# A change to a kernel

A Trainium2 kernel in raw Bass. Each change is traced through the code before it is run; then its result is given, and at the end why.

## The inputs

From the reference program:

~~~python
kernel_name = 'mk_early_fusion_d1_tok_img768_r4_2d7279'
~~~

The reference program's inputs, by name, type and shape:

~~~text
x: float32 [32, 3, 224, 224]
txt: float32 [32, 77, 192]
L0_tok_W: float32 [192, 768]
L0_tok_b: float32 [192]
L0_ffn_fc1_w: float32 [768, 192]
L0_ffn_fc1_b: float32 [768]
L0_ffn_fc2_w: float32 [192, 768]
L0_ffn_fc2_b: float32 [192]
L0_ffn_gate_pair: float32 [6, 2, 192]
L0_ffn_atom_in_w: float32 [5, 768, 192]
L0_ffn_atom_in_b: float32 [5, 768]
L0_ffn_atom_out_w: float32 [5, 192, 768]
L0_ffn_atom_out_b: float32 [5, 192]
L0_ffn_balance_bias: float32 [6, 2]
~~~

## The kernel

This version passes the check below. Parts that the changes do not touch are left out, as marked.

~~~python
from contextlib import ExitStack
import concourse.bass as bass
import concourse.mybir as mybir
ALU = mybir.AluOpType
ACT = mybir.ActivationFunctionType
AX = mybir.AxisListType
F32 = mybir.dt.float32
F16 = mybir.dt.float16
U32 = mybir.dt.uint32
ABSMAX = bass.bass_isa.ReduceOp.absmax
NB = 32
D = 192
NI = 196
S = 273
PD = 768
KP = PD // 128
HID = 768
# ... lines 18 to 24 stand in the diff
NC = -(-NB // GC)
PCL = (NB - (NC - 1) * GC) * MC
ONE, HI, HI2, LO2, LO1, VW = 1, 2, 194, 258, 322, 450
FLO2, FLO1, FW = 192, 256, 384
SCALE = D ** -0.5
SHIFT = 15 * 0.6931471805599453 - D ** 0.5
MASKED = -30000.0
TOP = 2.0 ** 14
COLS_A, COLS_B = S, S - 128
PCOL_B, PCOL_C, PCOLS = COLS_A, COLS_A + COLS_B, COLS_A + COLS_B + MC
LOOPED = NB - 10
LN_SLOT = LOOPED + 2
WARM_UP = 24
N_STEP = NB * 2 // 4
PAIRS = [(0, 3), (0, 4), (1, 3), (1, 4), (2, 3), (2, 4)]
def atom_tokens(a):
    return (2 * a, 1, 2, 0) if a < 3 else (a - 3, 2, 3, 1)
def valid(n, last):
# ... lines 43 to 52 stand in the diff
        def sb(name, shape, dt, within=ctx):
            return within.enter_context(nc.sbuf_tensor(name, shape, dt))
        def sem(name):
            return ctx.enter_context(nc.semaphore(name))
        bank = [ctx.enter_context(nc.psum_tensor(f"bank{b}", [128, 512], F32)) for b in range(8)]
        h = sb("h", [128, 2 * NB, D], F32)
        hc = sb("hc", [PC, NC, D], F32)
        b2_sb = sb("b2_sb", [128, D], F32)
        ident = sb("ident", [128, 128], F16)
        ident32 = sb("ident32", [128, 128], F32)
        w1hi = sb("w1hi", [128, 2, HID], F16)
        w1lo = sb("w1lo", [128, 2, HID], F16)
        w2hi = sb("w2hi", [128, KH, D], F16)
        w2lo = sb("w2lo", [128, KH, D], F16)
        b1_sb = sb("b1_sb", [128, KH], F32)
        peak = sb("peak", [128, 3], F32)
        peaks = sb("peaks", [128, 4], F32)
        pow2 = sb("pow2", [128, 4], F32)
        up = sb("up", [128, 4], F32)
        down = sb("down", [128, 4], F32)
        shift = sb("shift", [128, 1], F32)
        eps = sb("eps", [128, 8], F32)
        half_neg = sb("half_neg", [128, 8], F32)
        x2 = sb("x2", [128, 2, 4, D], F32)
        v2 = sb("v2", [128, 2, 4, FW], F16)
        xt2 = sb("xt2", [128, 2, 3, 512], F16)
        st2 = sb("st2", [128, 4, 6], F32)
        mv2 = sb("mv2", [128, 4, 2], F32)
# ... lines 81 to 93 stand in the diff
        ct = sb("ct", [128, 4, NC * PC], F16, actx)
        x32 = sb("x32", [128, 2, 2, D], F32, actx)
        p32 = sb("p32", [128, 2, PCOLS], F32, actx)
        phi = sb("phi", [128, 2, PCOLS], F16, actx)
        plo = sb("plo", [128, 2, PCOLS], F16, actx)
        xc32 = sb("xc32", [PC, NC, D], F32, actx)
        vcp = sb("vcp", [PC, NC, VW], F16, actx)
        ac = sb("ac", [MC, 2, D], F32, actx)
        st = sb("st", [128, 2, 6], F32, actx)
        mv = sb("mv", [128, 2, 2], F32, actx)
        ve = sb("ve", [128, 2], F32, actx)
        rstd = sb("rstd", [128, 2], F32, actx)
        stc = sb("stc", [PC, NC, 6], F32, actx)
        mvc = sb("mvc", [PC, NC, 2], F32, actx)
        vec = sb("vec", [PC, NC], F32, actx)
        rstdc = sb("rstdc", [PC, NC], F32, actx)
        rden = sb("rden", [128, 3], F32, actx)
        actx.close()
        bctx = ctx.enter_context(ExitStack())
        g32 = sb("g32", [128, 3, 512], F32, bctx)
        ghi = sb("ghi", [128, 2, KH, 512], F16, bctx)
        glo = sb("glo", [128, 2, KH, 512], F16, bctx)
        acp = sb("acp", [PC, NC, D], F32, bctx)
# ... lines 117 to 123 left out
        xcls = sb("xcls", [96, 2, D], F32, bctx)
        gw_sb = sb("gw_sb", [96, 2, 2, D], F32, bctx)
        gb_sb = sb("gb_sb", [96, 2, 2], F32, bctx)
        scr = sb("scr", [96, D], F32, bctx)
        dots = sb("dots", [96, 2, 5], F32, bctx)
        sq = sb("sq", [96, 2, 3], F32, bctx)
        rn = sb("rn", [96, 2, 3], F32, bctx)
        lg = sb("lg", [96, 2, 8], F32, bctx)
        stk = sb("stk", [96, 2, 6], F32, bctx)
        mvk = sb("mvk", [96, 2, 2], F32, bctx)
        xct1 = sb("xct1", [128, NCLS, NB], F32, bctx)
        xct2 = sb("xct2", [64, NCLS, NB], F32, bctx)
# ... lines 136 to 144 stand in the diff
        ps_f1 = [bank[2], bank[6], bank[7]]
# ... lines 146 to 152 stand in the diff
        ld_vc = [sem(f"ld_vc{b}") for b in range(4)]
        st_split = sem("st_split")
        st_ac = [sem(f"st_ac{b}") for b in range(2)]
        ld_acp = sem("ld_acp")
        st_cls = sem("st_cls")
        ld_ain = sem("ld_ain")
# ... lines 159 to 165 stand in the diff
        c_stat = sem("c_stat")
        c_mv = sem("c_mv")
        c_ve = sem("c_ve")
        c_rstd = sem("c_rstd")
        c_norm = sem("c_norm")
        c_hi = sem("c_hi")
        c_split = sem("c_split")
        c_turned = sem("c_turned")
        c_kept = sem("c_kept")
        w_peak = sem("w_peak")
        w_peaks = sem("w_peaks")
        w_pow = sem("w_pow")
        w_split = sem("w_split")
        warmed = sem("warmed")
        toka_done = sem("toka_done")
        tokb_done = sem("tokb_done")
        ha_ready = sem("ha_ready")
        hb_ready = sem("hb_ready")
# ... lines 184 to 232 left out
        last_step = N_STEP + 2
        def schedule(eng, slot, step, slot_stages=None, step_stages=None):
# ... lines 235 to 255 left out
            with eng.Fori(0, (N_STEP - 10) // 2) as t:
                for c in range(8, 10):
                    step(t, c)
            for s in range(N_STEP - 2, last_step + 1):
                one_step(s)
        def early(s):
            return isinstance(s, int) and s < 3
        def tiles(s):
            if isinstance(s, int) and s >= N_STEP:
                return (4, PC) if s == N_STEP else (1, PCL)
            return 4, 128
        def sums(s, k):
            return ps_ct if isinstance(s, int) and s == N_STEP + 1 else ps_f2[k // 2]
        def rows(s, k):
            if isinstance(s, int) and s >= N_STEP:
                return hc[0:tiles(s)[1], 4 * (s - N_STEP) + k, :]
            return h[:, s * 4 + k, :]
        def rows_all(s):
            n, m = tiles(s)
            if isinstance(s, int) and s >= N_STEP:
                return hc[0:m, 4 * (s - N_STEP):4 * (s - N_STEP) + n, :]
            return h[:, bass.ds(s * 4, 4), :]
        def tiles_before(s):
            return s * 4 if not isinstance(s, int) or s <= N_STEP + 1 else 4 * (N_STEP + 1) + 1
        def pairs_before(s):
            return s * 2 if not isinstance(s, int) or s <= N_STEP + 1 else 2 * (N_STEP + 1) + 1
        block = ctx.enter_context(nc.Block())
# ... lines 283 to 302 stand in the diff
            eng.dma_start(w1st[:, :, :], fc1).then_inc(ld_ffn, 16)
            eng.dma_start(w2st[:, :, :], fc2).then_inc(ld_ffn, 16)
            eng.dma_start(b1_sb[:, :], b1).then_inc(ld_ffn, 16)
            eng.dma_start(b2_sb[:, :], b2).then_inc(ld_ffn, 16)
# ... lines 307 to 314 stand in the diff
                    if after(i, 1):
# ... lines 316 to 322 stand in the diff
                eng.wait_ge(st_cls, 16 * NB)
                for j in range(2):
                    eng.dma_start(hcls[:, j, :],
                                  rows_cls[3 * j:3 * j + 3].rearrange("n b d -> (n b) d")).then_inc(ld_hcls, 16)
                eng.dma_start(gw_sb[:, :, :, :], gatew).then_inc(ld_gate, 16)
                eng.dma_start(gb_sb[:, :, :], gateb).then_inc(ld_gate, 16)
                for dst, src in ((ain1_sb[:, :, :], ain1), (ain2_sb[:, :, :], ain2), (abin_sb[:, :, :], abin)):
                    eng.dma_start(dst, src).then_inc(ld_ain, 16)
                for dst, src in ((aout_sb[:, :, :, :], aout), (about1_sb[:, :], about1), (about2_sb[:, :], about2)):
                    eng.dma_start(dst, src).then_inc(ld_aout, 16)
                for b in range(2):
                    eng.wait_ge(st_ac[b], 16 * NB // 2)
                eng.dma_start(acp[:, 0:NC - 1, :],
                              attn_c[0:(NC - 1) * PC, :].rearrange("(c p) d -> p c d", p=PC)).then_inc(ld_acp, 16)
                eng.dma_start(acp[0:PCL, NC - 1, :], attn_c[(NC - 1) * PC:NB * MC, :]).then_inc(ld_acp, 16)
            def step(t, c):
                s = t * 2 + c
                if valid(s - 1, last_step):
                    n, m = tiles(s - 1)
                    eng.wait_ge(y_ready, tiles_before(s - 1) + n)
                    if isinstance(s, int) and s - 1 >= N_STEP:
                        g = 4 * (s - 1 - N_STEP)
                        dst = out_c[0:m, g:g + n, :]
                    else:
                        dst = out_ab[s - 1]
                    eng.dma_start(dst, rows_all(s - 1)).then_inc(st_out, 16)
            def class_out():
                eng.wait_ge(k_out, 4)
                eng.dma_start(out_cls, hcls[:, :, :]).then_inc(st_out, 16)
            schedule(eng, slot, step, {NB - 1: load_classes}, {N_STEP - 1: class_out})
            eng.wait_ge(st_out, 16 * (last_step + 1))
        @block.tensor
        def _(eng):
            eng.wait_ge(masks_ready, 1)
            for _ in range(WARM_UP):
# ... lines 358 to 381 stand in the diff
                    return
# ... lines 383 to 389 stand in the diff
                    for k, src in enumerate(split_columns(v[:, b, a, :])):
                        mm = eng.transpose(ps_t[a][:, k, :], src, ident[:, :])
                mm.then_inc(t_done, 1)
            def split_columns(r):
                return r[:, HI:HI + 128], r[:, LO1:LO1 + 128], r[:, HI2:HI2 + 128], r[:, HI + 128:HI2 + 64]
            def product(out, b, t0, t1, s0, s1):
                X = xt[:, b]
                eng.matmul(out, X[:, 0, t0:t1], X[:, 0, s0:s1], start=True, stop=False)
                eng.matmul(out, X[:, 0, t0:t1], X[:, 1, s0:s1], start=False, stop=False)
                eng.matmul(out, X[:, 1, t0:t1], X[:, 0, s0:s1], start=False, stop=False)
                eng.matmul(out, X[:, 3, t0:t1], X[:, 2, s0:s1], start=False, stop=False)
                eng.matmul(out, X[64:128, 2, t0:t1], X[64:128, 3, s0:s1], start=False, stop=False)
            def scores(t, c):
                n, b = t * 4 + c, c % 2
                if not valid(n, NB):
                    return
# ... lines 406 to 418 stand in the diff
                n, b, pb = t * 4 + c, c % 4, c % 2
                if not valid(n, NB):
                    return
                eng.wait_ge(p_exp, 4 * (n + 1))
                eng.wait_ge(p_lo, 2 * (n + 1))
                eng.wait_ge(ld_vc[b], (t + (c // 4 + 1)) * 16)
                if after(n, 1):
                    eng.wait_ge(attn_added, 3 * n)
                blocks = ((128, 0), (128, PCOL_B - 128), (MC, PCOL_C - 256))
                for q, (s0, s1, out) in enumerate(((0, 128, ps_o[:, 0:D + 1]), (128, 256, ps_o[:, D + 1:2 * D + 2]),
                                                   (256, S, ps_oc[0:MC, 0:D + 1]))):
                    for r in range(q + 1):
                        m, col = blocks[r]
                        row = vc[:, b, :] if r == 2 else v[:, b, r, :]
                        hi, lo = phi[0:m, pb, col + s0:col + s1], plo[0:m, pb, col + s0:col + s1]
                        eng.matmul(out, hi, row[:, ONE:HI2], start=(r == 0), stop=False)
                        eng.matmul(out, lo, row[:, ONE:HI2], start=False, stop=False)
                        eng.matmul(out[:, 129:D + 1], hi, row[:, LO2:LO1], start=False, stop=False)
                        mm = eng.matmul(out[:, 1:129], hi, row[:, LO1:VW], start=False, stop=(r == q))
                mm.then_inc(pv_done, 1)
            def turn_c():
                eng.wait_ge(masks_ready, 3)
# ... lines 441 to 453 stand in the diff
            def turn2(t, c):
                s, b = t * 2 + c, c % 2
                if not valid(s, last_step):
                    return
                n, m = tiles(s)
                eng.wait_ge(v2hi_ready, s + 1)
                eng.wait_ge(v2lo_ready, 2 * (s + 1))
                if isinstance(s, int) and s == 0:
                    eng.wait_ge(ha_ready, NB)
                    eng.wait_ge(hb_ready, NB)
                if after(s, 1):
                    eng.wait_ge(xt2_ready, pairs_before(s))
                for k in range(n):
                    for j, src in enumerate((v2[0:m, b, k, 0:128], v2[0:m, b, k, FLO1:FW], v2[0:m, b, k, 128:FLO1])):
                        mm = eng.transpose(ps_t2[k // 2][:, k % 2, j, 0:m], src, ident[0:m, 0:m])
                    if k % 2 or k == n - 1:
                        mm.then_inc(t2_done, 1)
            def fc1_products(t, c):
                s, b = t * 2 + c, c % 2
                if not valid(s, last_step):
# ... lines 474 to 477 left out
                if isinstance(s, int) and s == 0:
# ... lines 479 to 481 left out
                for q in range(KH):
                    if after(s, 1) or q >= 3:
                        eng.wait_ge(gelu_done, s * KH + (q - 2))
                    if isinstance(s, int) and s in (4, 5) and q < 3:
                        eng.wait_ge(k_gelu, 3 * ((4, 5, 6) if s == 4 else (10, 8, 9))[q])
                    out = ps_f1[q % 3][:, 0:N]
                    w = slice(128 * q, 128 * q + 128)
# ... lines 489 to 494 left out
            def fc2_products(t, c):
                s, b = t * 2 + c, c % 2
                if not valid(s, last_step):
# ... lines 498 to 501 left out
                if isinstance(s, int) and s == 0:
                    eng.wait_ge(attn_added, 3 * NB)
                if after(s, 1) and not (isinstance(s, int) and s == N_STEP + 1):
                    eng.wait_ge(y_ready, tiles_before(s))
                for k in range(n):
                    out = sums(s, k)[0:m, D * (k % 2):D * (k % 2) + D]
                    for q in range(KH):
# ... lines 509 to 511 left out
                        mm = eng.matmul(out, lo, w2hi[:, q, :], start=False, stop=(q == KH - 1))
                    if k % 2 or k == n - 1:
                        mm.then_inc(f2_done, 1)
# ... lines 515 to 518 left out
            def turn_classes():
                eng.wait_ge(k_xcls, 2)
                for j in range(2):
                    w = slice(96 * j, 96 * j + 96)
                    eng.transpose(ps_ct[:, w], xcls[:, j, 0:128], ident32[0:96, 0:96])
                    mm = eng.transpose(ps_ct[0:64, 192 + 96 * j:288 + 96 * j], xcls[:, j, 128:D],
                                       ident32[0:96, 0:96])
                mm.then_inc(k_turned, 1)
            def class_hidden(first, last):
# ... lines 528 to 531 left out
                for a in range(first, last):
                    n0, dn, n, _ = atom_tokens(a)
                    for q in range(KH):
# ... lines 535 to 538 left out
                        w = slice(128 * q, 128 * q + 128)
                        eng.matmul(out, ain1_sb[:, a, w], xct1[:, n0:n0 + dn * (n - 1) + 1:dn, :],
                                   start=True, stop=False)
                        mm = eng.matmul(out, ain2_sb[:, a, w], xct2[:, n0:n0 + dn * (n - 1) + 1:dn, :],
                                        start=False, stop=True)
                        if q % 3 == 2:
                            mm.then_inc(k_hid, 1)
            def class_outputs(half):
                if half == 0:
# ... lines 548 to 551 left out
                m, d0 = ((64, 128), (128, 0))[half]
                out = ps_ct[0:m, 0:384].rearrange("p (r n b) -> p r n b", r=2, n=NCLS)
                for a in range(NATOM):
                    n0, dn, n, r = atom_tokens(a)
                    for q in range(KH):
                        mm = eng.matmul(out[:, 1 - r, n0:n0 + dn * (n - 1) + 1:dn, :],
# ... lines 558 to 560 left out
                    mm.then_inc(k_cand, 1)
            def class_back(j):
# ... lines 563 to 566 left out
                for r in range(2):
                    out = ps_ct[0:96, D * r:D * r + D]
                    eng.transpose(out[:, 0:128], cand1[:, r, 3 * j:3 * j + 3, :], ident32[:, :])
                    mm = eng.transpose(out[:, 128:D], cand2[:, r, 3 * j:3 * j + 3, :], ident32[0:64, 0:64])
                mm.then_inc(k_back, 1)
            schedule(eng, slot, step, None,
                     {2: turn_classes, 3: lambda: class_hidden(0, 3), 4: lambda: class_hidden(3, NATOM),
                      5: lambda: class_outputs(0), 6: lambda: class_outputs(1), 7: lambda: class_back(0),
                      N_STEP - 2: lambda: class_back(1),
                      N_STEP: lambda: eng.wait_ge(k_out, 4)})
        @block.scalar
        def _(eng):
            eng.wait_ge(c_norm, NC)
            eng.copy(vcp[:, :, HI:HI2], xc32[:, :, :]).then_inc(c_hi, 1)
            eng.copy(vcp[:, :, HI2:LO2], xc32[:, :, 128:D]).then_inc(c_hi, 1)
            def keep_columns_b(t, c):
                n, b = t * 4 + c, c % 2
                if not valid(n, NB):
                    return
                eng.wait_ge(t_done, n + 1)
                if after(n, 2):
                    eng.wait_ge(qk_done, n - 1)
                eng.copy(xt[:, b, :, 128:256], ps_t[1][:, :, :]).then_inc(xt_ready, 1)
            def exponents(t, c):
                n, b = t * 4 + c, c % 2
                if valid(n, NB):
                    eng.wait_ge(qk_done, n + 1)
                    if after(n, 2):
                        eng.wait_ge(p_lo, 2 * (n - 1))
                        eng.wait_ge(pv_done, n - 1)
                    for dst in (p32, phi):
                        for m, c0, c1 in ((128, 0, PCOL_C), (MC, PCOL_C, PCOLS)):
                            eng.activation(dst[0:m, b, c0:c1], ps_s[0:m, c0:c1], ACT.Exp, bias=shift[0:m, 0:1],
                                           scale=SCALE).then_inc(p_exp, 1)
            def high_parts(t, c):
                n, b = t * 4 + c, c % 4
                if valid(n, NB):
                    eng.wait_ge(x32_ready, 2 * (n + 1))
                    if after(n, 4):
# ... lines 606 to 616 left out
            def high_rows(n, b):
                k, m = tiles(n)
                eng.wait_ge(x2_ready, tiles_before(n) + k)
                if after(n, 2):
                    eng.wait_ge(t2_done, pairs_before(n - 1))
                eng.copy(v2[0:m, b, 0:k, 0:D], x2[0:m, b, 0:k, :]).then_inc(v2hi_ready, 1)
            def gelu(t, c, q):
# ... lines 624 to 626 left out
                if after(s, 1) or q >= 3:
# ... lines 628 to 630 left out
            def gelu_hi(t, c, q):
# ... lines 632 to 634 left out
                if q == 0 and after(s, 2):
# ... lines 636 to 638 left out
            def step(t, c):
                s = t * 2 + c
                if valid(s, last_step):
# ... lines 642 to 647 left out
                if valid(n, last_step) and not early(n):
# ... lines 649 to 660 left out
            def class_outputs(half):
                eng.wait_ge(ld_aout, 16 * 3)
                m, dst, bias = ((64, cand2, about2_sb), (128, cand1, about1_sb))[half]
                src = ps_ct[0:m, 0:384].rearrange("p (r n b) -> p r n b", r=2, n=NCLS)
                for a in range(NATOM):
                    n0, dn, n, r = atom_tokens(a)
                    eng.wait_ge(k_cand, NATOM * (half + 1))
# ... lines 668 to 670 left out
                if half == 0:
                    eng.wait_ge(k_abs, 2)
                    eng.activation(lg[:, :, 3], lg[:, :, 2], ACT.Tanh, scale=0.5).then_inc(k_tanh, 1)
            schedule(eng, slot, step,
                     {1: high_weights, LN_SLOT + 1: lambda: high_rows(0, 0), LN_SLOT + 3: lambda: high_rows(1, 1),
                      LN_SLOT + 6: lambda: high_rows(2, 0)},
                     {3: lambda: class_hidden(0, 3), 4: lambda: class_hidden(3, NATOM),
                      5: lambda: class_outputs(0), 6: lambda: class_outputs(1)})
        @block.gpsimd
        def _(eng):
            eng.memset(half_neg[:, :], -0.5).then_inc(const_ready, 1)
            eng.memset(eps[:, :], EPS).then_inc(const_ready, 1)
            eng.memset(shift[:, :], SHIFT).then_inc(const_ready, 1)
# ... lines 684 to 700 stand in the diff
            eng.tensor_tensor(rstdc[:, :], vec[:, :], half_neg[0:PC, 0:NC], ALU.pow).then_inc(c_rstd, 1)
            def slot(t, c):
                n, b = t * 4 + (c + 1), (c + 1) % 2
                if valid(n, NB):
                    if isinstance(n, int) and n == 0:
                        eng.wait_ge(c_kept, NC)
                    if after(n, 2):
                        eng.wait_ge(qk_done, n - 1)
                    eng.tensor_copy(xt[:, b, :, 256:S], ct[:, :, bass.ds(n * MC, MC)]).then_inc(xtc_ready, 1)
                n, b = t * 4 + (c + 2), (c + 2) % 4
                if valid(n, NB):
                    eng.wait_ge(mv_ready, 2 * (n + 1))
                    eng.tensor_tensor(ve[:, :], mv[:, :, 1], eps[:, 0:2], ALU.add).then_inc(ve_ready, 1)
# ... lines 714 to 723 left out
            def scale_rows(n):
                k, m = tiles(n)
                eng.wait_ge(mv2_ready, tiles_before(n) + k)
                eng.tensor_tensor(ve2[0:m, 0:k], mv2[0:m, 0:k, 1], eps[0:m, 0:k], ALU.add).then_inc(ve2_ready, 1)
# ... lines 728 to 736 left out
            def bias_rows(n):
                k, m = tiles(n)
                if isinstance(n, int) and n <= 3:
                    eng.wait_ge(st_cls, 16 * (2 * n + 2 if early(n) else NB))
                r = rows_all(n)
                eng.tensor_tensor(r, r, b2_sb[0:m, :].unsqueeze(1).to_broadcast([m, k, D]),
                                  ALU.add).then_inc(h2b_ready, 1)
            def step(t, c):
                n = t * 2 + (c + 2)
                if valid(n, last_step) and not early(n):
# ... lines 747 to 756 left out
            def class_scale():
                eng.wait_ge(k_dve, 4)
                eng.tensor_tensor(lg[:, :, 0], mvk[:, :, 1], eps[0:96, 0:2], ALU.add).then_inc(k_ve, 1)
                eng.wait_ge(k_ve, 1)
                eng.tensor_tensor(lg[:, :, 1], lg[:, :, 0], half_neg[0:96, 0:2], ALU.pow).then_inc(k_rstd, 1)
            def class_norms():
                eng.wait_ge(k_gates, 1)
                eng.tensor_tensor(rn[:, :, :], sq[:, :, :],
                                  half_neg[0:96, 0:6].rearrange("p (a b) -> p a b", a=2), ALU.pow).then_inc(k_rn, 1)
            schedule(eng, slot, step,
                     {0: weight_peaks,
                      LN_SLOT: lambda: scale_and_bias(0), LN_SLOT + 1: lambda: low_rows(0, 0),
                      LN_SLOT + 2: lambda: scale_and_bias(1), LN_SLOT + 3: lambda: low_rows(1, 1),
                      LN_SLOT + 4: lambda: scale_and_bias(2), LN_SLOT + 6: last_low_rows},
# ... lines 771 to 776 stand in the diff
            for g in range(NC):
                eng.wait_ge(c_stat, g + 1)
                eng.bn_aggr(mvc[:, g, :], stc[:, g, :]).then_inc(c_mv, 1)
            eng.wait_ge(c_rstd, 1)
            for g in range(NC):
                eng.tensor_scalar(xc32[:, g, :], hc[:, g, :], mvc[:, g, 0:1], rstdc[:, g:g + 1],
                                  ALU.subtract, ALU.mult).then_inc(c_norm, 1)
            def split_rows_c():
                eng.wait_ge(c_hi, 2)
                eng.tensor_tensor(vcp[:, :, LO1:VW], xc32[:, :, 0:128], vcp[:, :, HI:HI + 128],
                                  ALU.subtract).then_inc(c_split, 1)
                eng.tensor_tensor(vcp[:, :, LO2:LO1], xc32[:, :, 128:D], vcp[:, :, HI2:LO2],
                                  ALU.subtract).then_inc(c_split, 1)
            def keep_c():
                for g in range(NC):
                    eng.wait_ge(c_turned, g + 1)
                    eng.tensor_copy(ct[:, :, PC * g:PC * g + PC], ps_tc[g][:, :, 0:PC]).then_inc(c_kept, 1)
            def low_probs(t, c):
                n, b = t * 4 + c, c % 2
                if not valid(n, NB):
                    return
                eng.wait_ge(p_exp, 4 * (n + 1))
                if after(n, 2):
                    eng.wait_ge(pv_done, n - 1)
                for m, c0, c1 in ((128, 0, PCOL_C), (MC, PCOL_C, PCOLS)):
# ... lines 802 to 820 stand in the diff
                if valid(t * 4 + c, NB):
                    eng.bn_aggr(mv[:, half, :], st[:, half, :]).then_inc(mv_ready, 1)
            def statistics_there(t, c, half):
                n = t * 4 + c
                if valid(n, NB):
                    eng.wait_ge(stat_done, n * 2 + (half + 1))
            def keep_columns(t, c):
                n, b = t * 4 + c, c % 2
                if not valid(n, NB):
                    return
                eng.wait_ge(t_done, n + 1)
                if after(n, 2):
                    eng.wait_ge(qk_done, n - 1)
                eng.tensor_copy(xt[:, b, :, 0:128], ps_t[0][:, :, :]).then_inc(xt_ready, 1)
            def normalise(t, c):
                n, b = t * 4 + c, c % 2
                if not valid(n, NB):
# ... lines 838 to 840 left out
                if after(n, 2):
                    eng.wait_ge(vlo_ready, 2 * (n - 1))
                for a in range(2):
                    eng.tensor_scalar(x32[:, b, a, :], hs[:, c % 4, a, :], mv[:, a, 0:1], rstd[:, a:a + 1],
                                      ALU.subtract, ALU.mult).then_inc(x32_ready, 1)
            def denominators(t, c):
                n = t * 4 + c
                if not valid(n, NB):
# ... lines 849 to 852 left out
            def add_attention(t, c):
                n, b = t * 4 + c, c % 2
                if not valid(n, NB):
                    return
                eng.wait_ge(rden_ready, 2 * (n + 1))
                for a in range(2):
                    eng.scalar_tensor_tensor(h[:, n * 2 + a, :], ps_o[:, (D + 1) * a + 1:(D + 1) * (a + 1)],
                                             rden[:, a:a + 1], hs[:, c % 4, a, :],
                                             ALU.mult, ALU.add).then_inc(attn_added, 1)
                if after(n, 2):
# ... lines 863 to 865 left out
            def slot(t, c):
                if not (isinstance(t, int) and c == NB - 1):
# ... lines 868 to 870 left out
                if isinstance(t, int) and c == -1:
# ... lines 872 to 879 left out
                if isinstance(t, int) and c == -2:
# ... lines 881 to 884 left out
                if isinstance(t, int) and c == NB - 2:
# ... lines 886 to 891 left out
            def weight_scales():
                eng.wait_ge(w_peaks, 1)
                eng.scalar_tensor_tensor(peaks[:, 3:4], peaks[:, 0:1], float(D), peaks[:, 1:2],
                                         ALU.mult, ALU.add).then_inc(w_pow, 1)
# ... lines 896 to 911 left out
            def statistics(s):
                n, m = tiles(s)
                if isinstance(s, int) and s == N_STEP:
                    eng.wait_ge(ld_acp, 32)
                    eng.tensor_tensor(hc[:, 0:NC - 1, :], hc[:, 0:NC - 1, :], acp[:, 0:NC - 1, :],
                                      ALU.add).then_inc(hc_ready, 1)
                    eng.tensor_tensor(hc[0:PCL, NC - 1, :], hc[0:PCL, NC - 1, :], acp[0:PCL, NC - 1, :],
                                      ALU.add).then_inc(hc_ready, 1)
                    eng.wait_ge(hc_ready, 2)
                if isinstance(s, int) and s <= 3:
# ... lines 922 to 929 left out
            def normalise2(s, b):
# ... lines 931 to 933 left out
                if after(s, 2):
# ... lines 935 to 938 left out
            def keep_columns2(t, c):
                s, b = t * 2 + c, c % 2
                if not valid(s, last_step):
                    return
                n, m = tiles(s)
                if after(s, 2):
# ... lines 945 to 950 left out
            def low_gelu(t, c, q):
                s = t * 2 + c
                if not valid(s, last_step):
# ... lines 954 to 956 left out
                if q == 0 and after(s, 2):
# ... lines 958 to 960 left out
            def outputs(t, c):
                s = t * 2 + c
                if not valid(s, last_step):
# ... lines 964 to 966 left out
                for k in range(n):
                    if k % 2 == 0:
                        eng.wait_ge(f2_done, pairs_before(s) + (k // 2 + 1))
                    eng.scalar_tensor_tensor(rows(s, k), sums(s, k)[0:m, D * (k % 2):D * (k % 2) + D],
                                             down[0:m, 1:2], rows(s, k), ALU.mult, ALU.add).then_inc(y_ready, 1)
            def step(t, c):
                n = t * 2 + (c + 2)
                coming = valid(n, last_step) and not early(n)
# ... lines 975 to 1003 left out
            def class_dots(j):
# ... lines 1005 to 1007 left out
                for k, (a, b) in enumerate(((xr, w0), (xr, w1), (xr, xr), (w0, w0), (w1, w1))):
                    eng.wait_ge(k_dve, 4 + 5 * j + k)
                    eng.tensor_tensor_reduce(scr[:, :], a, b, 1.0, 0.0, ALU.mult, ALU.add,
# ... lines 1011 to 1015 left out
            def class_gates():
# ... lines 1017 to 1025 left out
                eng.tensor_tensor(lg[:, :, 6], lg[:, :, 4], lg[:, :, 5], ALU.add).then_inc(k_dve, 1)
# ... lines 1027 to 1029 left out
            def class_weights():
                eng.wait_ge(k_abs, 2)
                eng.wait_ge(k_tanh, 1)
                eng.tensor_scalar(lg[:, :, 4], lg[:, :, 3], 0.5, 0.5, ALU.mult, ALU.add).then_inc(k_dve, 1)
# ... lines 1034 to 1039 left out
            def class_sum(j):
                eng.wait_ge(k_back, j + 1)
                for r in range(2):
                    if r:
                        eng.wait_ge(k_out, 2 * j + 1)
                    eng.scalar_tensor_tensor(hcls[:, j, :], ps_ct[0:96, D * r:D * r + D], lg[:, j, 6 - r:7 - r],
                                             hcls[:, j, :], ALU.mult, ALU.add).then_inc(k_out, 1)
# ... lines 1047 to 1052 left out
            schedule(eng, slot, step,
                     {0: weight_maxima, 1: weight_scales, LOOPED: lambda: low_weights(0),
                      LOOPED + 1: lambda: low_weights(1),
                      LN_SLOT: lambda: moments(0), LN_SLOT + 1: lambda: normalise2(0, 0),
                      LN_SLOT + 2: lambda: moments(1), LN_SLOT + 3: lambda: normalise2(1, 1),
                      LN_SLOT + 4: lambda: moments(2), LN_SLOT + 5: lambda: normalise2(2, 0)},
                     {1: class_rows, 2: columns_and_dots, 3: class_squares, 4: class_gates, 7: class_weights,
                      N_STEP - 2: lambda: class_sum(1)})
_OUT_AB = (N_STEP, 128, 4, D)
_OUT_C = (PC, NC, D)
_OUT_CLS = (96, 2, D)
def kernel(**inputs):
    import numpy as np
    import concourse.bacc as bacc
    from concourse import mybir as mb
# ... lines 1068 to 1073 stand in the diff
    fc1 = a["L0_ffn_fc1_w"].T
    ain = a["L0_ffn_atom_in_w"].transpose(2, 0, 1)
    aout = a["L0_ffn_atom_out_w"].transpose(0, 2, 1).reshape(NATOM, KH, 128, D)
    about = a["L0_ffn_atom_out_b"].T
    def per_class(w):
        w = w.reshape(2, 3, 1, *w.shape[1:]).swapaxes(0, 1)
# ... lines 1080 to 1086 stand in the diff
        "txtc": txtc.reshape(NC, PC, D).transpose(1, 0, 2),
        "fc1": np.stack([fc1[:128], np.concatenate([fc1[128:], fc1[128:]])], 1),
        "b1": a["L0_ffn_fc1_b"].reshape(KH, 128).T,
        "fc2": a["L0_ffn_fc2_w"].T.reshape(KH, 128, D).transpose(1, 0, 2),
        "b2": np.broadcast_to(a["L0_ffn_fc2_b"], (128, D)),
        "gatew": per_class(a["L0_ffn_gate_pair"]),
        "gateb": per_class(a["L0_ffn_balance_bias"]),
        "ain1": ain[:128],
        "ain2": ain[128:],
        "abin": a["L0_ffn_atom_in_b"].reshape(NATOM, KH, 128).transpose(2, 0, 1),
        "aout": aout.transpose(2, 0, 1, 3),
        "about1": about[:128],
        "about2": about[128:],
    }
    nc = bacc.Bacc("TRN2", target_bir_lowering=False, num_devices=1)
    arrays, args = {}, []
    for name, val in laid.items():
        val = np.ascontiguousarray(val)
        arrays[f"in_{name}"] = val
        args.append(nc.dram_tensor(f"in_{name}", val.shape, mb.dt.from_np(val.dtype), kind="ExternalInput").ap())
    for name, shape in (("ab", _OUT_AB), ("c", _OUT_C), ("cls", _OUT_CLS)):
        args.append(nc.dram_tensor(f"out_{name}", shape, F32, kind="ExternalOutput").ap())
# ... lines 1109 to 1115 stand in the diff
    return out
~~~

## The check

Each version is built for the chip and then run in the instruction-level simulator with its race detector on. The run must end, and the outputs must be finite and agree with the reference within bounds. A version can fail by a data race, a semaphore race, a deadlock, NaN or inf, wrong values, a read of memory that it has not written, or a refusal by the build. The simulator fills memory that was never written with NaN and refuses most reads of bytes that still belong to an earlier tile. The race detector takes semaphore waits and drains, with what follows from them, as order. Queue order serves between TensorE's matmuls and transposes, except in the row-tile case below; on another engine it does not order a compute instruction's write after an earlier compute instruction's read, whatever the distance. It also counts as data races, when nothing orders them, two engines on one PSUM bank and 32-partition quadrant, reads included; two matmuls from different row tiles of one tiling mode into one bank and quadrant; and two Pool instructions in which different Q7 cores both read or both write the same 16 partitions, the cores being counted from each operand's start partition. A wait on an engine's compute instruction covers its earlier compute instructions. Most reads of SBUF or PSUM bytes last written under another tensor's name are refused, padding included.

## Change 1, to the kernel above

~~~diff
--- before.py
+++ after.py
@@ -18,7 +18,10 @@
 KH = HID // 128
 NCLS, NATOM = 6, 5
 EPS = 1e-5
-MB = NI - 128
+HB = 64
+NL = NI - 128 - HB
+NT = HB - NL
+NP = NB // 2
 MC = S - 256
 GC = 7
 PC = GC * MC
@@ -43,10 +46,11 @@
     return not isinstance(n, int) or 0 <= n < last
 def after(n, least):
     return not isinstance(n, int) or n >= least
-def build(nc, x, wtok, btok, txtb, txtc, fc1, b1, fc2, b2, gatew, gateb, ain1, ain2, abin,
+def build(nc, xa, xb, xl, wtok, btok, txtb, txtc, fc1, b1, fc2, b2, gatew, gateb, ain1, ain2, abin,
           aout, about1, about2, out_ab, out_c, out_cls):
     split_c = nc.dram_tensor("split_c", [NC * PC, VW], F16).ap()
     attn_c = nc.dram_tensor("attn_c", [NC * PC, D], F32).ap()
+    left = nc.dram_tensor("left", [NB, NL, D], F32).ap()
     rows_cls = nc.dram_tensor("rows_cls", [NCLS, NB, D], F32).ap()
     ctx = ExitStack()
     with ctx:
@@ -81,13 +85,17 @@
         ve2 = sb("ve2", [128, 4], F32)
         rstd2 = sb("rstd2", [128, 4], F32)
         actx = ctx.enter_context(ExitStack())
-        x_sb = sb("x_sb", [128, 4, KP, NI], F32, actx)
+        xa_sb = sb("xa_sb", [128, 4, KP, 128], F32, actx)
+        xb_sb = sb("xb_sb", [128, 2, KP, 128], F32, actx)
+        xl_sb = sb("xl_sb", [128, KP, 128], F32, actx)
+        left_sb = sb("left_sb", [128, D], F32, actx)
         wtok_sb = sb("wtok_sb", [128, KP, D], F32, actx)
         w1st = sb("w1st", [128, 2, HID], F32, actx)
         w2st = sb("w2st", [128, KH, D], F32, actx)
         hs = sb("hs", [128, 4, 2, D], F32, actx)
         btok_sb = sb("btok_sb", [128, D], F32, actx)
         never = sb("never", [128, 128], F16, actx)
+        never_odd = sb("never_odd", [128, 128], F16, actx)
         v = sb("v", [128, 4, 2, VW], F16, actx)
         vc = sb("vc", [MC, 4, VW], F16, actx)
         xt = sb("xt", [128, 2, 4, S + 1], F16, actx)
@@ -136,9 +144,9 @@
         gt = sb("gt", [128, KH, 2, NCLS, NB], F32, bctx)
         cand1 = sb("cand1", [128, 2, NCLS, NB], F32, bctx)
         cand2 = sb("cand2", [64, 2, NCLS, NB], F32, bctx)
-        ps_tok = [bank[0], bank[1]]
+        ps_a, ps_b, ps_left = bank[0], [bank[1], bank[7]], bank[5]
         ps_t = [bank[b][:, :].bitcast(F16)[:, 0:512].rearrange("p (k n) -> p k n", k=4) for b in (2, 6)]
-        ps_tc = [bank[b][:, :].bitcast(F16)[:, 0:512].rearrange("p (k n) -> p k n", k=4) for b in (6, 7, 3, 4, 5)]
+        ps_tc = [bank[b][:, :].bitcast(F16)[:, 0:512].rearrange("p (k n) -> p k n", k=4) for b in (6, 2, 3, 4, 5)]
         ps_s = bank[3]
         ps_o, ps_oc = bank[4], bank[5]
         ps_t2 = [bank[b][:, :].bitcast(F16)[:, 0:768].rearrange("p (a k n) -> p a k n", a=2, k=3) for b in (0, 1)]
@@ -146,7 +154,12 @@
         ps_f2 = [bank[4], bank[5]]
         ps_ct = bank[3]
         ld_w = sem("ld_w")
-        ld_x = [sem(f"ld_x{b}") for b in range(4)]
+        ld_xa = [sem(f"ld_xa{b}") for b in range(4)]
+        ld_xb = [sem(f"ld_xb{b}") for b in range(2)]
+        ld_xl = sem("ld_xl")
+        st_left = sem("st_left")
+        left_done = sem("left_done")
+        left_ready = sem("left_ready")
         ld_txtc = sem("ld_txtc")
         ld_txtb = [sem(f"ld_txtb{b}") for b in range(4)]
         ld_ffn = sem("ld_ffn")
@@ -159,7 +172,7 @@
         ld_aout = sem("ld_aout")
         ld_hcls = sem("ld_hcls")
         ld_gate = sem("ld_gate")
-        ld_first = sem("ld_first")
+        ld_wfirst = sem("ld_wfirst")
         st_out = sem("st_out")
         const_ready = sem("const_ready")
         masks_ready = sem("masks_ready")
@@ -283,20 +296,28 @@
         @block.sync
         def _(eng):
             half = KP // 2
-            eng.dma_start(wtok_sb[:, 0:half, :], wtok[:, 0:half, :]).then_inc(ld_first, 16)
-            eng.dma_start(x_sb[:, 0, 0:half], x[0, :, 0:half]).then_inc(ld_first, 16)
+            eng.dma_start(wtok_sb[:, 0:half, :], wtok[:, 0:half, :]).then_inc(ld_wfirst, 16)
+            eng.dma_start(xl_sb[:, :, :], xl).then_inc(ld_xl, 16)
             eng.dma_start(wtok_sb[:, half:KP, :], wtok[:, half:KP, :]).then_inc(ld_w, 16)
-            eng.dma_start(x_sb[:, 0, half:KP], x[0, :, half:KP]).then_inc(ld_x[0], 16)
+            eng.dma_start(btok_sb[:, :], btok).then_inc(ld_w, 16)
+            eng.dma_start(xb_sb[:, 0], xb[0]).then_inc(ld_xb[0], 16)
+            eng.dma_start(xa_sb[:, 0], xa[0]).then_inc(ld_xa[0], 16)
             eng.dma_start(hc[:, :, :], txtc).then_inc(ld_txtc, 16)
-            eng.dma_start(btok_sb[:, :], btok).then_inc(ld_w, 16)
-            eng.dma_start(hs[MB:128, 0, 1, :], txtb[0]).then_inc(ld_txtb[0], 16)
-            eng.dma_start(x_sb[:, 1], x[1]).then_inc(ld_x[1], 16)
-            for n in range(1, 4):
-                eng.dma_start(hs[MB:128, n, 1, :], txtb[n]).then_inc(ld_txtb[n], 16)
-            eng.dma_start(x_sb[:, 2], x[2]).then_inc(ld_x[2], 16)
+            eng.dma_start(xa_sb[:, 1], xa[1]).then_inc(ld_xa[1], 16)
+            eng.wait_ge(left_ready, 1)
+            eng.dma_start(left.rearrange("b n d -> (b n) d"), left_sb[:, :]).then_inc(st_left, 16)
+            eng.dma_start(xb_sb[:, 1], xb[1]).then_inc(ld_xb[1], 16)
+            eng.dma_start(xa_sb[:, 2], xa[2]).then_inc(ld_xa[2], 16)
+            def load_rows(n, c):
+                at = HB * (1 - c % 2)
+                eng.dma_start(hs[at:at + NL, c % 4, 1, :], left[n]).then_inc(ld_txtb[c % 4], 16)
+                eng.dma_start(hs[at + NL:at + HB, c % 4, 1, :], txtb[n]).then_inc(ld_txtb[c % 4], 16)
+            eng.wait_ge(st_left, 16)
+            for n in range(4):
+                load_rows(n, n)
             eng.wait_ge(c_split, 2)
             eng.dma_start(split_c.rearrange("(c p) d -> p c d", p=PC), vcp[:, :, :]).then_inc(st_split, 16)
-            eng.dma_start(x_sb[:, 3], x[3]).then_inc(ld_x[3], 16)
+            eng.dma_start(xa_sb[:, 3], xa[3]).then_inc(ld_xa[3], 16)
             eng.wait_ge(st_split, 16)
             for n in range(4):
                 eng.dma_start(vc[:, n, :], split_c[n * MC:(n + 1) * MC, :]).then_inc(ld_vc[n], 16)
@@ -307,8 +328,15 @@
             def slot(t, c):
                 i = t * 4 + c
                 if valid(i, NB) and valid(i + 6, NB) or isinstance(i, int) and -2 <= i < 0:
-                    eng.wait_ge(tokb_done, i + 3)
-                    eng.dma_start(x_sb[:, (c + 2) % 4], x[i + 6]).then_inc(ld_x[(c + 2) % 4], 16)
+                    eng.wait_ge(toka_done, i + 3)
+                    eng.dma_start(xa_sb[:, (c + 2) % 4], xa[i + 6]).then_inc(ld_xa[(c + 2) % 4], 16)
+                if isinstance(i, int) and i == -2:
+                    eng.wait_ge(tokb_done, 1)
+                    eng.dma_start(xb_sb[:, 0], xb[2]).then_inc(ld_xb[0], 16)
+                if c % 2 and (not isinstance(i, int) or i + 8 < NB):
+                    p = (c + 3) // 2
+                    eng.wait_ge(tokb_done, t * 2 + (p + 1))
+                    eng.dma_start(xb_sb[:, p % 2], xb[t * 2 + (p + 2)]).then_inc(ld_xb[p % 2], 16)
                 if valid(i, NB):
                     eng.wait_ge(attn_added, 3 * (i + 1))
                     eng.dma_start(attn_c[bass.ds(i * MC, MC), :], ac[:, c % 2, :]).then_inc(st_ac[c % 2], 16)
@@ -316,7 +344,7 @@
                         eng.wait_ge(st_cls, 16 * i)
                     eng.dma_start(rows_cls[:, bass.ds(i, 1), :], h[0:NCLS, bass.ds(i * 2, 1), :]).then_inc(st_cls, 16)
                     if valid(i + 4, NB):
-                        eng.dma_start(hs[MB:128, c % 4, 1, :], txtb[i + 4]).then_inc(ld_txtb[c % 4], 16)
+                        load_rows(i + 4, c)
                         eng.dma_start(vc[:, c % 4, :],
                                       split_c[bass.ds((i + 4) * MC, MC), :]).then_inc(ld_vc[c % 4], 16)
             def load_classes():
@@ -358,24 +386,31 @@
                 warm = eng.transpose(ps_t[0][:, 0, :], ident[:, :], ident[:, :])
             warm.then_inc(warmed, 1)
             eng.wait_ge(warmed, 1)
-            def tokens(t, c, half):
-                n, b, m = t * 4 + c, c % 4, (128, MB)[half]
+            def patch_products(out, patches):
+                for k in range(KP):
+                    mm = eng.matmul(out[:, 0:D], patches[:, k, :], wtok_sb[:, k, :], start=(k == 0), stop=(k == KP - 1))
+                return mm
+            def last_tokens():
+                eng.wait_ge(ld_wfirst, 16)
+                eng.wait_ge(ld_xl, 16)
+                eng.wait_ge(ld_w, 32)
+                patch_products(ps_left, xl_sb).then_inc(left_done, 1)
+            def tokens_a(t, c):
+                n, b = t * 4 + c, c % 4
                 if not valid(n, NB):
                     return
-                if half == 0:
-                    if isinstance(n, int) and n == 0:
-                        eng.wait_ge(ld_first, 32)
-                    else:
-                        eng.wait_ge(ld_x[b], (t + (c // 4 + 1)) * 16)
+                eng.wait_ge(ld_xa[b], (t + (c // 4 + 1)) * 16)
                 if after(n, 1):
-                    eng.wait_ge((ha_ready, hb_ready)[half], n)
-                for k in range(KP):
-                    if isinstance(n, int) and n == 0 and half == 0 and k == KP // 2:
-                        eng.wait_ge(ld_w, 32)
-                        eng.wait_ge(ld_x[0], 16)
-                    mm = eng.matmul(ps_tok[half][0:m, 0:D], x_sb[:, b, k, 128 * half:128 * half + m],
-                                    wtok_sb[:, k, :], start=(k == 0), stop=(k == KP - 1))
-                mm.then_inc((toka_done, tokb_done)[half], 1)
+                    eng.wait_ge(ha_ready, n)
+                patch_products(ps_a, xa_sb[:, b]).then_inc(toka_done, 1)
+            def tokens_b(t, c):
+                n, b = t * 2 + c, c % 2
+                if not valid(n, NP):
+                    return
+                eng.wait_ge(ld_xb[b], (t + (c // 2 + 1)) * 16)
+                if after(n, 2):
+                    eng.wait_ge(hb_ready, n * 2 - 2)
+                patch_products(ps_b[b], xb_sb[:, b]).then_inc(tokb_done, 1)
             def turn(t, c):
                 n, b = t * 4 + c, c % 4
                 if not valid(n, NB):
@@ -383,7 +418,7 @@
                 eng.wait_ge(vhi_ready, 2 * (n + 1))
                 eng.wait_ge(vlo_ready, 2 * (n + 1))
                 if isinstance(n, int) and n == 0:
-                    eng.wait_ge(c_kept, 1)
+                    eng.wait_ge(c_kept, 2)
                 if after(n, 1):
                     eng.wait_ge(xt_ready, 2 * n)
                 for a in range(2):
@@ -406,13 +441,14 @@
                 eng.wait_ge(xt_ready, 2 * (n + 1))
                 eng.wait_ge(xtc_ready, n + 1)
                 if isinstance(n, int) and n == 0:
-                    eng.wait_ge(masks_ready, 3)
+                    eng.wait_ge(masks_ready, 6)
                 if after(n, 1):
                     eng.wait_ge(p_exp, 4 * n)
                 for t0, t1, col, width in ((0, 128, 0, COLS_A), (128, 256, PCOL_B, COLS_B), (256, S, PCOL_C, MC)):
                     m = t1 - t0
                     product(ps_s[0:m, col:col + width], b, t0, t1, t0, S)
-                    mm = eng.matmul(ps_s[0:m, col:col + m], ident[0:m, 0:m], never[0:m, 0:m],
+                    mask = never_odd if t0 == 128 and c % 2 else never
+                    mm = eng.matmul(ps_s[0:m, col:col + m], ident[0:m, 0:m], mask[0:m, 0:m],
                                     start=False, stop=True)
                 mm.then_inc(qk_done, 1)
             def values(t, c):
@@ -441,13 +477,19 @@
                 eng.wait_ge(c_split, 2)
                 for g in range(NC):
                     for k, src in enumerate(split_columns(vcp[:, g, :])):
+                        if g == NC - 1 and k == 0:
+                            eng.wait_ge(left_ready, 1)
                         mm = eng.transpose(ps_tc[g][:, k, 0:PC], src, ident[0:PC, 0:PC])
                     mm.then_inc(c_turned, 1)
             def slot(t, c):
-                tokens(t, c + 2, 0)
+                if isinstance(t, int) and c == -2:
+                    last_tokens()
+                    tokens_b(0, 0)
+                tokens_a(t, c + 2)
                 if isinstance(t, int) and c == -1:
                     turn_c()
-                tokens(t, c + 2, 1)
+                if c % 2:
+                    tokens_b(t, (c + 3) // 2)
                 turn(t, c + 1)
                 values(t, c)
                 scores(t, c + 1)
@@ -684,17 +726,24 @@
             eng.memset(ident[:, :], 0.0).then_inc(const_ready, 1)
             eng.memset(ident32[:, :], 0.0).then_inc(const_ready, 1)
             eng.memset(never[:, :], 0.0).then_inc(const_ready, 1)
+            eng.memset(never_odd[:, :], 0.0).then_inc(const_ready, 1)
             eng.memset(v[:, :, :, ONE:HI], 1.0).then_inc(const_ready, 1)
             eng.memset(v[:, :, :, 0:ONE], 0.0).then_inc(const_ready, 1)
             eng.memset(vcp[:, :, ONE:HI], 1.0).then_inc(const_ready, 1)
             eng.memset(vcp[:, :, 0:ONE], 0.0).then_inc(const_ready, 1)
-            eng.wait_ge(const_ready, 10)
+            eng.wait_ge(const_ready, 11)
             eng.affine_select(out=ident[:, :], in_=ident[:, :], compare_op=ALU.not_equal, fill=1.0,
                               base=0, pattern=[[-1, 128]], channel_multiplier=1).then_inc(masks_ready, 1)
             eng.affine_select(out=ident32[:, :], in_=ident32[:, :], compare_op=ALU.not_equal, fill=1.0,
                               base=0, pattern=[[-1, 128]], channel_multiplier=1).then_inc(masks_ready, 1)
             eng.affine_select(out=never[:, :], in_=never[:, :], compare_op=ALU.is_ge, fill=MASKED,
                               base=0, pattern=[[1, 128]], channel_multiplier=-1).then_inc(masks_ready, 1)
+            eng.affine_select(out=never_odd[:, :], in_=never_odd[:, :], compare_op=ALU.is_ge, fill=MASKED,
+                              base=0, pattern=[[1, 128]], channel_multiplier=-1).then_inc(masks_ready, 1)
+            eng.wait_ge(masks_ready, 4)
+            eng.memset(never_odd[0:HB, HB:128], MASKED).then_inc(masks_ready, 1)
+            eng.memset(never_odd[HB:128, 0:HB], 0.0).then_inc(masks_ready, 1)
+            eng.wait_ge(masks_ready, 6)
             eng.wait_ge(c_mv, NC)
             eng.tensor_tensor(vec[:, :], mvc[:, :, 1], eps[0:PC, 0:NC], ALU.add).then_inc(c_ve, 1)
             eng.wait_ge(c_ve, 1)
@@ -771,6 +820,9 @@
                      {1: class_scale, 3: class_norms})
         @block.vector
         def _(eng):
+            eng.wait_ge(left_done, 1)
+            eng.wait_ge(ld_w, 32)
+            eng.tensor_tensor(left_sb[:, :], ps_left[:, 0:D], btok_sb[:, :], ALU.add).then_inc(left_ready, 1)
             eng.wait_ge(ld_txtc, 16)
             for g in range(NC):
                 eng.bn_stats(stc[:, g, :], hc[:, g, :]).then_inc(c_stat, 1)
@@ -802,19 +854,23 @@
                     eng.tensor_tensor(plo[0:m, b, c0:c1], p32[0:m, b, c0:c1], phi[0:m, b, c0:c1],
                                       ALU.subtract).then_inc(p_lo, 1)
             def add_bias(t, c, half):
-                n, b, m = t * 4 + c, c % 4, (128, MB)[half]
+                n, b = t * 4 + c, c % 4
                 if not valid(n, NB):
                     return
-                done, ready = ((toka_done, ha_ready), (tokb_done, hb_ready))[half]
-                eng.wait_ge(done, n + 1)
-                eng.tensor_tensor(hs[0:m, b, half, :], ps_tok[half][0:m, 0:D], btok_sb[0:m, :],
-                                  ALU.add).then_inc(ready, 1)
+                if half == 0:
+                    eng.wait_ge(toka_done, n + 1)
+                    eng.tensor_tensor(hs[:, b, 0, :], ps_a[:, 0:D], btok_sb[:, :], ALU.add).then_inc(ha_ready, 1)
+                else:
+                    p = slice(HB * (c % 2), HB * (c % 2) + HB)
+                    eng.wait_ge(tokb_done, t * 2 + (c // 2 + 1))
+                    eng.tensor_tensor(hs[p, b, 1, :], ps_b[c // 2 % 2][p, 0:D], btok_sb[p, :],
+                                      ALU.add).then_inc(hb_ready, 1)
             def statistics1(t, c, half):
                 n, b = t * 4 + c, c % 4
                 if not valid(n, NB):
                     return
                 if half:
-                    eng.wait_ge(ld_txtb[b], (t + (c // 4 + 1)) * 16)
+                    eng.wait_ge(ld_txtb[b], (t + (c // 4 + 1)) * 32)
                 eng.wait_ge((ha_ready, hb_ready)[half], n + 1)
                 eng.bn_stats(st[:, half, :], hs[:, b, half, :]).then_inc(stat_done, 1)
             def aggregate(t, c, half):
@@ -1068,6 +1124,7 @@
     from concourse.bass_utils import run_bass_kernel_spmd as run
     a = {k: np.asarray(val) for k, val in inputs.items()}
     x = a["x"].reshape(NB, 3, 14, 16, 14, 16).transpose(0, 1, 3, 5, 2, 4).reshape(NB, KP, 128, NI)
+    x = x.transpose(0, 2, 1, 3)
     txt = a["txt"]
     txtc = np.zeros((NC * PC, D), txt.dtype)
     txtc[:NB * MC] = txt[:, 77 - MC:].reshape(NB * MC, D)
@@ -1080,7 +1137,9 @@
         w = np.broadcast_to(w, (3, 2, NB) + w.shape[3:])
         return w.swapaxes(1, 2).reshape(96, 2, *w.shape[3:])
     laid = {
-        "x": x.transpose(0, 2, 1, 3),
+        "xa": x[..., :128],
+        "xb": x[..., 128:128 + HB].reshape(NP, 2, 128, KP, HB).transpose(0, 2, 3, 1, 4).reshape(NP, 128, KP, 2 * HB),
+        "xl": x[..., 128 + HB:].transpose(1, 2, 0, 3).reshape(128, KP, NB * NL),
         "wtok": a["L0_tok_W"].T.reshape(KP, 128, D).transpose(1, 0, 2),
         "btok": np.broadcast_to(a["L0_tok_b"], (128, D)),
         "txtb": txt[:, :77 - MC],
@@ -1109,7 +1168,9 @@
     build(nc, *args)
     r = run(nc, [arrays], core_ids=[0]).results[0]
     out = np.empty((NB, S, D), np.float32)
-    out[:, :256] = np.asarray(r["out_ab"]).reshape(N_STEP, 128, 2, 2, D).transpose(0, 2, 3, 1, 4).reshape(NB, 256, D)
+    ab = np.asarray(r["out_ab"]).reshape(N_STEP, 128, 2, 2, D).transpose(0, 2, 3, 1, 4)
+    out[:, :256] = ab.reshape(NB, 256, D)
+    out[1::2, 128:128 + HB], out[1::2, 128 + HB:256] = ab[:, 1, 1, HB:], ab[:, 1, 1, :HB]
     out[:, 256:] = np.asarray(r["out_c"]).transpose(1, 0, 2).reshape(NC * PC, D)[:NB * MC].reshape(NB, MC, D)
     cls = np.asarray(r["out_cls"]).reshape(3, NB, 2, D).transpose(1, 2, 0, 3)
     out[:, :NCLS] = cls.reshape(NB, NCLS, D)
~~~

### Trace

1. Diff in order.
   - Constants: MB goes; HB=64, NL=4, NT=60, NP=16 come.
   - Arguments `xa, xb, xl`; DRAM `left` [32,4,192].
   - SBUF: `x_sb` becomes `xa_sb`, `xb_sb`, `xl_sb`, `left_sb`; `never_odd` added.
   - PSUM: `ps_a` bank 0, `ps_b` banks 1 and 7, `ps_left` bank 5; `ps_tc[1]` moves from bank 7 to 2.
   - Semaphores `ld_xa`, `ld_xb`, `ld_xl`, `st_left`, `left_done`, `left_ready`, `ld_wfirst`.
   - Sync: new loads, `load_rows`, slot loads.
   - Tensor: `last_tokens`, `tokens_a`, `tokens_b`, waits in `turn`, `scores`, `turn_c`, odd mask.
   - Pool: `never_odd`, counts 11, 4, 6.
   - Vector: left bias, `add_bias`, wait of 32.
   - Host: packing and output unpermuting.

2. Host packing. x becomes (32,128,6,196). `xb` goes (16,2,128,6,64) to (16,128,6,2,64): columns 0:64 the even sample, 64:128 the odd. `xl` is (128,6,32,4), so product row 4n+j is sample n, token 192+j, matching `left.rearrange("b n d -> (b n) d")`. The `laid` order equals the argument order.

3. Rows of half b. Even n: bias writes 0:64, `at`=64, left 64:68, text 68:128. Odd n: bias 64:128, left 0:4, text 4:64. All 128 rows are written with no overlap. Sample i+4 keeps the parity of c.

4. Does the mask follow the odd order? `never` keeps column minus partition >= 0. For odd samples partitions 64:128 come first. Keys 0:64 against queries 64:128 must be masked: `memset(never_odd[0:HB, HB:128], MASKED)`. Keys 64:128 against queries 0:64 are open: memset 0.0. The diagonal blocks remain causal. `c % 2` is the parity of n since t adds 4. The output swap `out[1::2, 128:192] = ab[:,1,1,64:]` undoes the order. Values and columns share one permutation, so the sums agree.

5. Pool counts. const_ready memsets: half_neg, eps, shift, ident, ident32, never, never_odd, four ones/zeros = 11. masks_ready: four selects, then two memsets = 6. The memset starting at partition 64 puts core 0 on partitions 64-79, where the select used core 4; the Trainium skill's GPSIMD page says such instructions need a semaphore wait. `wait_ge(masks_ready, 4)` stands before and the wait of 6 after. The two memsets touch disjoint partitions. `scores` waits 6, so PE sees the finished mask.

6. Start-up, bank 5. PE waits ld_wfirst 16, ld_xl 16, ld_w 32 (second half of wtok plus btok), all issued by Sync before its `wait_ge(left_ready, 1)`. Vector waits left_done 1 and ld_w 32, then signals left_ready. PE needs masks_ready 1 from Pool, which waits on nobody by then. Sync stores `left_sb`, waits st_left 16, and only then reads `left`. No cycle; the DRAM read is ordered. `ps_tc[4]` is bank 5 too, guarded by the left_ready wait at g=4, k=0.

7. c_split wait on Sync. Before it xa[0..2], xb[0..1] and all four first row sets are issued; the exact place of `split_rows_c` on Vector is left out, but token work for samples 0 and 1 has its inputs already. xa[3] is needed only at slot 1.

8. Bank 2 and bank 7. `ps_tc[0]` and `[1]` use banks 6 and 2, the `ps_t` banks; `turn` for n=0 waits c_kept 2, which covers both. Bank 7 is later `ps_f1[2]`. Could step 0 write it while Vector reads tokens? `turn2` for s=0 waits hb_ready 32 and must precede fc1, so the last read of banks 1 and 7 is done.

9. `tokens_b` trips. Slot -2: pair 0; slot -1: pair 1, bank 7; slot 1: pair 2, bank 1, wait hb_ready 2, samples 0 and 1 read. Middle slot 15: pair 9, wait 16, samples 14 and 15 of pair 7 read. Slot 27: pair 15; slot 29 gives pair 16, refused by `valid`. Vector waits tokb_done n//2+1 and reads `ps_b[c // 2 % 2]`, same pair, same start partition on all operands.

10. Loads of xb. Sync slot -2 waits tokb_done 1 and loads pair 2 into buffer 0; slot -1 waits 2, pair 3 into 1; slot 1 waits 3, pair 4 into 0; slot 23 waits 14, pair 15 into 1. Slot 25 fails `i + 8 < NB`. PE waits (n//2+1)*16, matching. At slot 1 Sync needs PE's pair 2, which comes before `values(1)` and needs only pair-2 data and early biases, so no cycle. xa: slot i waits toka_done i+3 and refills sample i+2's buffer.

11. ld_txtb: two loads of 16 per sample, wait 32 per round. The next round's increments follow attn_added 3(i+1), after the old wait passed. No semaphore race.

12. Does bias b of sample n overwrite hs while attention of n-4 still reads it? tokb_done now comes earlier than before: pair n//2 is issued at slot n-3 or n-4, where PE has not yet required attn_added for n-4. Queue order does not cover this on Vector. But `values(n-3)` waits attn_added 3(n-3), and Vector must wait for its pv_done before `add_attention(n-3)`, an earlier slot than this bias; toka_done n+1 carries the same fact. The `slot` body and the wait in `denominators` are left out, yet that product cannot be used without it. The suspicion closes on the printed PE wait.

13. Space. Scope A loses 18816 B and gains 12288+6144+3072+768+256=22528. A is about 85 KB and the persistent part about 84 KB, far below the roughly 208 KiB usable.

14. Overlay with scope B. g32 and ghi occupy A offsets 0:18432, exactly xa and xb, read by PE before `turn2`. glo 18432:30720 lies over xl, left_sb, wtok and part of w1st. left_sb's store is covered by st_left before the row loads that Vector awaits. acp lies over w1st and w2st, last used by `low_weights` at slots LOOPED and LOOPED + 1, and its load comes after attn_added 96 through st_cls. hs starts at 37632, reached only by loads after attn_added 96 through st_cls. `ac`'s last stores precede the class-row stores on that queue; the skill's DMA page says a completed later descriptor means earlier reads finished. Shifted offsets expose no new live reader.

15. Weighing. Counts, banks, permutation and mask all close. The riskiest new access is the early half-b bias into hs, closed by `eng.wait_ge(attn_added, 3 * n)` in `values` through pv_done. Left-out lines of Vector's slot carry the remaining doubt. The forecast is a pass.

Verdict before the run: it passes the check (chance of passing: 86 in 100).

### Result

The version passed the check.

## Why change 1 passed

A near version failed with a data race:

~~~text
RaceCondition: Serialization hazard (Pool instruction with Q7 core 0 writing SBUF partitions 64-79 then Pool instruction with Q7 core 4 writing SBUF partitions 64-79): the earlier instruction is Pool instruction #22 and engine Pool is only synchronized with Pool instructions through #20 when the current instruction issues; two Q7 cores both reading, or both writing, the same 16 SBUF partitions at the same time can corrupt data and hang the Pool engine (seen on trn2 hardware). Make the Pool engine wait for the earlier instruction's completion before it issues the current one.
Earlier instruction:
[cut]
~~~

From that version to this one:

~~~diff
--- before.py
+++ after.py
@@ -147,5 +147,5 @@
         ps_a, ps_b, ps_left = bank[0], [bank[1], bank[7]], bank[5]
         ps_t = [bank[b][:, :].bitcast(F16)[:, 0:512].rearrange("p (k n) -> p k n", k=4) for b in (2, 6)]
-        ps_tc = [bank[b][:, :].bitcast(F16)[:, 0:512].rearrange("p (k n) -> p k n", k=4) for b in (6, 7, 3, 4, 5)]
+        ps_tc = [bank[b][:, :].bitcast(F16)[:, 0:512].rearrange("p (k n) -> p k n", k=4) for b in (6, 2, 3, 4, 5)]
         ps_s = bank[3]
         ps_o, ps_oc = bank[4], bank[5]
@@ -331,5 +331,8 @@
                     eng.wait_ge(toka_done, i + 3)
                     eng.dma_start(xa_sb[:, (c + 2) % 4], xa[i + 6]).then_inc(ld_xa[(c + 2) % 4], 16)
-                if c % 2 and valid(i + 8, NB):
+                if isinstance(i, int) and i == -2:
+                    eng.wait_ge(tokb_done, 1)
+                    eng.dma_start(xb_sb[:, 0], xb[2]).then_inc(ld_xb[0], 16)
+                if c % 2 and (not isinstance(i, int) or i + 8 < NB):
                     p = (c + 3) // 2
                     eng.wait_ge(tokb_done, t * 2 + (p + 1))
@@ -416,5 +419,5 @@
                 eng.wait_ge(vlo_ready, 2 * (n + 1))
                 if isinstance(n, int) and n == 0:
-                    eng.wait_ge(c_kept, 1)
+                    eng.wait_ge(c_kept, 2)
                 if after(n, 1):
                     eng.wait_ge(xt_ready, 2 * n)
@@ -741,4 +744,5 @@
             eng.memset(never_odd[0:HB, HB:128], MASKED).then_inc(masks_ready, 1)
             eng.memset(never_odd[HB:128, 0:HB], 0.0).then_inc(masks_ready, 1)
+            eng.wait_ge(masks_ready, 6)
             eng.wait_ge(c_mv, NC)
             eng.tensor_tensor(vec[:, :], mvc[:, :, 1], eps[0:PC, 0:NC], ALU.add).then_inc(c_ve, 1)
~~~

The change adds `eng.memset(never_odd[HB:128, 0:HB], 0.0)`, whose output starts at partition 64. Cores are counted from the operand's start, so core 0 writes partitions 64-79. The next Pool compute instruction, the `tensor_tensor` into `vec[:, :]`, starts at partition 0 and spans PC = 7*17 = 119 partitions; there core 4 writes 64-79. Different tensors do not matter: the conflict is over partitions.

`eng.wait_ge(masks_ready, 6)` stands between them: four selects plus two memsets. The wait for `c_mv` concerns Vector's work and says nothing about these memsets. The earlier `eng.wait_ge(masks_ready, 4)` protects the memsets from the selects only.

The near version lacks the wait for 6. Its message names core 0 then core 4 writing 64-79, earlier instruction #22, with Pool synchronised only through #20. The pair is likely that memset and the `vec` write. The deciding rule comes from the check and the message, which reports the hazard as real on trn2.

Other differing lines keep further places right, not run separately (the rewritten condition on `i + 8` picks the same slots as `valid(i + 8, NB)` did): `ps_tc[1]` moves off bank 7, which `ps_b[1]` uses, with `c_kept` 2 guarding banks 6 and 2. The added load of `xb[2]` supplies the second increment of `ld_xb[0]` that pair 2 awaits; without it, slot 1's load waits for pair 2 itself.

The trace in hindsight. The forecast was right. Step 5 decided it: it found the shifted cores and both waits, but did not name the `vec` write that the wait for 6 protects, and step 15 ranked another access as riskiest.
Step 5, "the Trainium skill's GPSIMD page says such instructions need a semaphore wait": that page's warning concerns reading partitions another core wrote; the write-write rule is the check's and the message's.
Step 14, "a completed later descriptor means earlier reads finished": the page limits this to one queue of one SDMA engine, and a later DMA may use fewer engines.
The other counts recompute correctly. Steps 7 and 12 leaned on left-out Vector lines, and step 14 on left-out scope B allocations; the pass settles these for the simulator only.

To carry over. When a Pool instruction with a nonzero start partition is added, compare its core-to-partition map with the Pool instructions before and after it, whatever tensors they use, and where different cores both read or both write the same 16 partitions, find a completion wait or an explicit drain between the two.
